# A change to a kernel

A Trainium2 kernel in raw Bass for eight cores. Each change is traced through the code before it is run; then its result is given, and at the end why.

## The inputs

From the reference program:

~~~python
kernel_name = 'mk_seq_postln_d1_jaxref_1024_9ee564'
~~~

The reference program's inputs, by name, type and shape, before any split over the cores:

~~~text
L0_attn_x: float32 [8, 2048, 1024]
L0_attn_W_DQ: float32 [1024, 256]
L0_attn_W_UQ: float32 [256, 1024]
L0_attn_W_QR: float32 [256, 512]
L0_attn_W_DKV: float32 [1024, 256]
L0_attn_W_UK: float32 [256, 1024]
L0_attn_W_UV: float32 [256, 1024]
L0_attn_W_KR: float32 [1024, 32]
L0_attn_W_O: float32 [1024, 1024]
L0_ffn_W_fc: float32 [4096, 1024]
L0_ffn_b_fc: float32 [4096]
L0_ffn_A_fc: float32 [16, 1024]
L0_ffn_B_fc: float32 [4096, 16]
L0_ffn_W_proj: float32 [1024, 4096]
L0_ffn_b_proj: float32 [1024]
L0_ffn_A_proj: float32 [16, 4096]
L0_ffn_B_proj: float32 [1024, 16]
~~~

## The kernel

This version passes the check below. Parts that the changes do not touch are left out, as marked.

~~~python
import itertools
import math
import numpy as np
import concourse.bass as bass
import concourse.mybir as mybir
from concourse.bass_utils import run_bass_kernel_spmd
F32 = mybir.dt.float32
F16 = mybir.dt.float16
BF16 = mybir.dt.bfloat16
I8 = mybir.dt.int8
AF = mybir.ActivationFunctionType
ALU = mybir.AluOpType
AXX = mybir.AxisListType.X
S = 2048
D = 1024
H = 16
DH = 64
DHR = 32
DL = 256
DQK = DH + DHR
FF = 4096
RL = 16
MAGIC = 12582912.0
ISQ = 1.0 / math.sqrt(float(DQK))
TC = 256
NTC = S // TC
HI = math.exp(80.0 * ISQ)
LO = math.exp(-80.0 * ISQ)
NPAIR = 8
def pair_units():
    units = []
    for qb in range(4):
        for kt in range(4 * qb + 1):
            units.append((qb, [kt]))
        units += [(qb, [4 * qb + 3, 4 * qb + 1]), (qb, [4 * qb + 2])]
    return units
TILES = pair_units()
NU = len(TILES)
NG = NU * NPAIR
QB_END = [sum(1 for qb, _ in TILES if qb <= b) for b in range(4)]
LAG = 5
NPT = 8
NK = 64
def parts(u):
    qb, kts = TILES[u]
    out, o = [], 0
    for kt in kts:
        qlo = max(512 * qb, 128 * kt)
        out.append((kt, qlo, 512 * qb + 512 - qlo, o))
        o += out[-1][2]
    return out
def width(u):
    return sum(n for _, _, n, _ in parts(u))
def diagonal(u):
    qb, kts = TILES[u]
    return 128 * sum(kt >= 4 * qb for kt in kts)
CLIPS = list(itertools.accumulate(
    (diagonal(g % NU) > 0) + (width(g % NU) > diagonal(g % NU)) for g in range(NG)))
SCALE_AT = NG - 26
def block_end(n):
    return NU * (n // 4) + QB_END[n % 4] - 1
LN_AT = {block_end(n) + LAG: n for n in range(4 * NPAIR)}
EXP_AT = {g + 1: n for g, n in LN_AT.items()}
NORM_AT = {g + 2: n for g, n in LN_AT.items()}
NEXT_AT = (5, 12, 18, 29)
def score_items():
    items = []
    for c in range(NPAIR):
        for u in range(NU):
            items.append(("unit", NU * c + u, 0))
            if u in NEXT_AT and c + 1 < NPAIR:
                items.append(("next", c + 1, NEXT_AT.index(u)))
            if NU * c + u == SCALE_AT + 8:
                items.append(("scale", 0, 0))
    return items
ITEMS = score_items()
def build():
    nc = bass.Bass("TRN2", target_bir_lowering=False)
    def din(name, shape):
        return nc.dram_tensor(name, list(shape), F32, kind="ExternalInput")
# ... lines 81 to 100 left out
    out = nc.dram_tensor("out", [D, S], F32, kind="ExternalOutput")
    base = (nc.sbuf_base + 63) // 64 * 64
    def at(name, shape, dtype, off):
        size = shape[1] * mybir.dt.size(dtype)
        assert off % 32 == 0 and base + off + size <= nc.sbuf_top, name
        return nc.alloc_sbuf_tensor_at(name, list(shape), dtype, offset=base + off)
    XA = at("XA", [128, 8 * S], BF16, 0)
    def xa(i, tok, n):
        c = 4096 * (tok // 512) + 512 * i + tok % 512
        return XA[:, c:c + n]
    WQR = at("WQR", [128, 4 * H * DHR], BF16, 139776)
    WUV = at("WUV", [128, 2 * D], BF16, 143872)
    WDQ = at("WDQ", [128, 8 * DL], BF16, 147968)
    WDKV = at("WDKV", [128, 8 * DL], BF16, 152064)
    WKR = at("WKR", [128, 16 * DHR], BF16, 156160)
    RC = at("RC", [128, S], BF16, 157184)
    RDm = at("RDm", [128, S], BF16, 161280)
    RT = [at("RT%d" % i, [128, 512], BF16, 165376 + 1024 * i) for i in range(2)]
    CQ = at("CQ", [128, 2 * S], BF16, 32768)
    CKV = at("CKV", [128, 2 * S], BF16, 40960)
    QRt = at("QRt", [128, 4 * S], BF16, 49152)
    WUQ = at("WUQ", [128, 2 * D], BF16, 65536)
    WUK = at("WUK", [128, 2 * D], BF16, 69632)
    KRt = at("KRt", [32, S], BF16, 193024)
    QK = [at("QK%d" % b, [128, 4 * S], BF16, 73728 + 16384 * b) for b in range(2)]
    QH = [[QK[b][:, 2048 * i:2048 * i + 2048] for i in range(2)] for b in range(2)]
    KH = [[QK[b][:, 4096 + 2048 * i:6144 + 2048 * i] for i in range(2)] for b in range(2)]
    VP = at("VP", [128, 16 * D], BF16, 106496)
    PTB = [at("PT%d" % i, [128, 1024], BF16, 139264 + 2048 * i) for i in range(NPT)]
    RD = [at("RD%d" % i, [128, 512], F32, 155648 + 2048 * i) for i in range(2)]
    STG = at("STG", [128, 4096], F32, 176640)
    WOB = at("WOB", [128, 8 * D], BF16, 193024)
    TRI = at("TRI", [128, 512], BF16, 209408)
    ONES = at("ONES", [128, 64], BF16, 176128)
    QX = [at("QX%d" % i, [128, 1024], F32, 163840 + 4096 * i) for i in range(3)]
    XR = [at("XR%d" % i, [128, 4096], F32, 32768 + 16384 * i) for i in range(3)]
    AFT = at("AFT", [128, 1024], BF16, 81920)
    APT = at("APT", [128, 1024], BF16, 83968)
    BSF = at("BSF", [128, 1024], BF16, 86016)
    BSP = at("BSP", [128, 1024], BF16, 88064)
    RTF = at("RTF", [128, 32 * D], BF16, 90112)
    RTP = [at("RTP%d" % i, [128, 4096], BF16, o) for i, o in
           enumerate([163840, 49152, 57344, 65536, 73728, 32768, 40960, 155648])]
    YB = [at("YB%d" % i, [128, 512], BF16, 155648 + 1024 * i) for i in range(2)]
    YQ = [at("YQ%d" % i, [128, 512], BF16, 157696 + 1024 * i) for i in range(2)]
    MBC = at("MBC", [128, 512], F32, 159744)
    RSC = at("RSC", [128, 512], F32, 161792)
    UPt = at("UPt", [128, TC], BF16, 172032)
    PTMP = [at("PTMP%d" % i, [128, TC], F32, 172544 + 1024 * i) for i in range(2)]
    TSQ = [at("TSQ%d" % i, [128, TC], BF16, 174592 + 512 * i) for i in range(2)]
    UO = at("UO", [128, 512], BF16, 175616)
    UZ = [at("UZ%d" % r, [128, 512], BF16, 185856 + 1024 * r) for r in range(4)]
    HH = at("HH", [128, 32 * TC], BF16, 193024)
    OST = [at("OST%d" % i, [128, TC], F32, 176640 + 1024 * i) for i in range(4)]
    OSX = [at("OSX%d" % i, [128, TC], F32, 193024 + 1024 * i) for i in range(8)]
    MB2 = at("MB2", [128, TC], F32, 180736)
    RS2 = at("RS2", [128, TC], F32, 181760)
    MXW = at("MXW", [128, 64], F32, 210432)
    MXT = at("MXT", [1, 256], F32, 159744)
    MX1 = at("MX1", [1, 64], F32, 211328)
    MXR = at("MXR", [128, 2], F32, 211584)
    SML = at("SML", [128, 16], F32, 211616)
    ONERF = at("ONERF", [1, 128], F32, 211680)
    ONEM = at("ONEM", [128, 128], BF16, 212192)
    BFCS = at("BFCS", [128, 32], F32, 212448)
    BPRS = at("BPRS", [128, 8], F32, 212576)
    MAGC = at("MAGC", [128, 1], F32, 212608)
    BIG = nc.alloc_psum_tensor("BIG", [128, 1024], F32)
    PSD = [nc.alloc_psum_tensor("PSD%d" % i, [128, 1024], F32) for i in range(2)]
    PSB = [PSD[0][:, 0:512], PSD[0][:, 512:1024], PSD[1][:, 0:512], PSD[1][:, 512:1024]] + \
        [nc.alloc_psum_tensor("PS%d" % i, [128, 512], F32) for i in (4, 5)]
    BK = [PSB[0], PSB[1], PSB[2], PSB[3], PSB[4], PSB[5], BIG[:, 0:512], BIG[:, 512:1024]]
    OB = [PSB[4], BIG[:, 0:512]]
    DB = [PSB[5], BIG[:, 512:1024]]
    UPB = [BK[0], BK[2], BK[3], BK[1], BK[4]]
    DNB = [BK[4], BK[5], BK[1]]
    sem = nc.alloc_semaphore
# ... lines 178 to 201 left out
    s_ax = sem("s_ax")
    d_x2 = [sem("d_x2_%d" % i) for i in range(4)]
    s_mxr = sem("s_mxr")
    d_mx = sem("d_mx")
    s_mx1 = sem("s_mx1")
    s_smm = sem("s_smm")
    s_sml = sem("s_sml")
    d_wo = sem("d_wo")
    s_wom = sem("s_wom")
    s_y = sem("s_y")
    d_qw = [sem("d_qw%d" % i) for i in range(7)]
    s_q1 = sem("s_q1")
    s_q1v = sem("s_q1v")
    s_q2 = sem("s_q2")
    s_yc = sem("s_yc")
    s_sq1 = sem("s_sq1")
    s_st1 = sem("s_st1")
    s_l1 = sem("s_l1")
    s_l1n = sem("s_l1n")
    s_l1r = sem("s_l1r")
    s_sub = sem("s_sub")
    s_xt = sem("s_xt")
    d_bias = sem("d_bias")
    d_ad = sem("d_ad")
    s_um = sem("s_um")
# ... lines 227 to 244 left out
    for stage, nb in (("A", 0), ("A", 1), ("B", 0), ("A", 2), ("B", 1), ("A", 3), ("B", 2), ("B", 3)):
# ... lines 246 to 251 left out
    ON_ACT = ("kv", "q", "v")
    ON_DVE = ("kr", "qr", "qs")
    acts = list(itertools.accumulate(1 if g[0] in ON_ACT else 0 for g in groups))
    dves = list(itertools.accumulate(1 if g[0] in ON_DVE else 0 for g in groups))
    def evicted(e, j):
        kind, nb, _ = groups[j]
        if kind in ON_ACT:
            e.wait_ge(s_eva, acts[j])
        elif kind in ON_DVE:
            e.wait_ge(s_evd, dves[j])
        elif kind == "pq":
            e.wait_ge(s_qcp, nb + 1)
        else:
            e.wait_ge(s_kcp, nb + 1)
    def piece(k):
        if k < 32:
            return wFCr[128 * k:128 * k + 128, :], RTF[:, 1024 * k:1024 * k + 1024], 0
        r = (k - 32) % 4
        return (wPRr[128 * (k - 32):128 * (k - 32) + 128, :],
                RTP[(k - 32) // 4][:, 1024 * r:1024 * r + 1024], 3)
    BUF = [k % 7 if k < 28 else k % 4 for k in range(NK)]
    USE = [BUF[:k + 1].count(BUF[k]) for k in range(NK)]
    def slot_of(k):
        b = BUF[k]
        return STG[:, 1024 * b:1024 * b + 1024] if b < 4 else QX[b - 4][:, :]
    def landed(e, k):
        e.wait_ge(d_qw[BUF[k]], 16 * USE[k])
    def quant_upto(dc):
        return min(NK, 53 + 3 * dc)
    def normal_of(s):
        return (s - 10) // 8, (s - 10) % 8
    def qk_of(b, i, nb):
        return QK[b][64 * i:64 * i + 64, :].rearrange("p (k h t) -> p k h t", k=2, h=2)[
            :, :, i, 512 * nb:512 * nb + 512]
    def released(e, j):
        kind, a, nb = ITEMS[j]
        if kind == "unit":
            e.wait_ge(s_exp, a + 1)
        elif kind == "next":
            e.wait_ge(s_qcp, 4 * a + nb + 1)
            e.wait_ge(s_kcp, 4 * a + nb + 1)
        else:
            e.wait_ge(s_sml, 1)
    def heads2(t, a, b):
        return t[:, 0:1024].rearrange("p (h x) -> p h x", h=2)[:, :, a:b]
    def y2(t, dc):
        return xa(dc, TC * t, TC)
    def sp(e):
        e.dma_start(BFCS[:, :], bFC[:, :]).then_inc(d_bias, 16)
# ... lines 301 to 305 left out
        def rotary(c):
            e.wait_ge(s_qro, 13 + c // 2)
            for i, lo in ((0, 64), (1, 32)):
                h = 2 * c + i
                e.dma_start(QK[c % 2][lo:lo + 32, 2048 * i:2048 * i + 2048],
                            QRt[32 * (h % 4):32 * (h % 4) + 32,
                                2048 * (h // 4):2048 * (h // 4) + 2048]).then_inc(d_qr[c % 2], 16)
# ... lines 313 to 317 left out
        e.wait_ge(s_mxr, 2)
        e.dma_start(MXT[0:1, 0:256], MXR[:, 0:2]).then_inc(d_mx, 16)
        e.wait_ge(s_ax, 64)
        for k in range(NK):
            if USE[k] > 1:
                e.wait_ge(s_q2, k - BUF[:k][::-1].index(BUF[k]))
            e.dma_start(slot_of(k), piece(k)[0]).then_inc(d_qw[BUF[k]], 16)
        for n in range(8 * NTC):
            t, dc = n // 8, n % 8
            e.wait_ge(s_o2, n + 1)
            src = OSX[dc] if t == NTC - 1 else OST[n % 4]
            e.dma_start(out[128 * dc:128 * dc + 128, TC * t:TC * t + TC],
                        src[:, 0:TC]).then_inc(d_out[n % 4], 16)
        for i in range(4):
            e.wait_ge(d_out[i], 16 * 2 * NTC)
    def pool(e):
        def load(dst, src, done):
            e.dma_start(dst, src).then_inc(done, 16)
# ... lines 336 to 350 left out
        for ci in range(64):
            mat = wFCr if ci < 32 else wPRr
            j = ci % 32
            if ci >= 4:
                e.wait_ge(s_ax, ci - 3)
            e.dma_start(STG[:, 1024 * (ci % 4):1024 * (ci % 4) + 1024],
                        mat[128 * j:128 * j + 128, :]).then_inc(d_ax[ci % 4], 16)
            if ci >= 40 and ci % 2 == 0 and ci < 56:
                ds = (ci - 40) // 2
                if ds == 0:
                    e.wait_ge(d_kr[0], 32)
                    e.wait_ge(d_kr[1], 32)
                e.dma_start(WOB[:, 1024 * ds:1024 * ds + 1024],
                            wOr[128 * ds:128 * ds + 128, :]).then_inc(d_wo, 16)
        e.wait_ge(s_kcp, 4 * NPAIR)
        e.wait_ge(s_qcp, 4 * NPAIR)
        e.wait_ge(d_qr[1], 32 * 4)
        for i in range(12):
            nb, o = i // 4, 1024 * (i % 4)
            e.wait_ge(s_qk, NU * (NPAIR - 1) + NU * i // 13)
            e.dma_start(XR[nb][:, o:o + 1024],
                        xP[:, 4096 * nb + o:4096 * nb + o + 1024]).then_inc(d_x2[nb], 16)
        for dst, src in ((AFT, aFCp), (APT, aPRp), (BSF, bFCp), (BSP, bPRp)):
            e.wait_ge(s_qk, NG - 6)
            e.dma_start(dst[:, :], src[:, :]).then_inc(d_ad, 16)
        e.wait_ge(s_xt, 8)
        for o in range(0, 4096, 1024):
            e.dma_start(XR[0][:, o:o + 1024], xP[:, 12288 + o:13312 + o]).then_inc(d_x2[3], 16)
    def pe(e):
        for k, (kind, nb, m) in enumerate(groups):
# ... lines 381 to 398 left out
            else:
# ... lines 400 to 419 left out
                for l, (lhs, rhs) in enumerate(pairs):
                    mm = e.matmul(bank[:, 0:512], lhs, rhs, start=(l == 0), stop=(l == 1))
            mm.then_inc(s_mm0, 1)
        def scores(g, slot):
            c, u = g // NU, g % NU
            for i, rows in ((0, 96), (1, 128)):
                for kt, qlo, ext, at in parts(u):
                    for hf in range(2):
                        mm = e.matmul(
                            PSD[slot][64 * hf:64 * hf + 64, 512 * i + at:512 * i + at + ext],
                            KH[c % 2][i][0:rows, 128 * kt + 64 * hf:128 * kt + 64 * hf + 64],
                            QH[c % 2][i][0:rows, qlo:qlo + ext], start=True, stop=True)
            mm.then_inc(s_qk, 1)
        def produce(c, nb, slot):
            for k, (w, x) in enumerate(((WUQ, CQ), (WUK, CKV))):
                for l in range(2):
                    for i in range(2):
                        o = D * l + 128 * c + 64 * i
                        mm = e.matmul(PSD[slot][64 * i:64 * i + 64, 512 * k:512 * k + 512],
                                      w[:, o:o + 64],
                                      x[:, 2048 * l + 512 * nb:2048 * l + 512 * nb + 512],
                                      start=(l == 0), stop=(l == 1))
            mm.then_inc(s_prd, 1)
        def attend(g):
            c, u = g // NU, g % NU
# ... lines 445 to 457 left out
            for kt, qlo, ext, at in parts(u):
                lq = qlo - 512 * qb
                for i in range(2):
                    mm = e.matmul(DB[n % 2][64 * i:64 * i + 64, lq:lq + ext], ONES[:, :],
                                  PTB[g % NPT][:, 512 * i + at:512 * i + at + ext],
                                  start=first, stop=last)
            mm.then_inc(s_pv, 1)
        e.wait_ge(s_zero, 4)
        e.wait_ge(s_ones, 1)
        e.wait_ge(s_eva, acts[-1])
        e.wait_ge(s_evd, dves[-1])
        for j, (kind, a, nb) in enumerate(ITEMS):
# ... lines 470 to 477 left out
            if kind == "unit":
                scores(a, j % 2)
                if a >= LAG and (j + 1 == len(ITEMS) or ITEMS[j + 1][0] != "next"):
                    attend(a - LAG)
            elif kind == "next":
                produce(a, nb, j % 2)
                attend(ITEMS[j - 1][1] - LAG)
            else:
                e.wait_ge(s_mx1, 16)
                e.matmul(PSD[j % 2][:, 0:6], ONERF[0:1, :], MX1[0:1, 32:38], start=True,
# ... lines 488 to 490 left out
        def sums(s):
            nb, ds = s // 8, s % 8
            bank = 4 + 2 * (nb % 2)
            if ds == 0:
                if nb < 2:
                    e.wait_ge(s_nrm, 4 * NPAIR - 1 + nb)
                elif nb >= 2:
                    e.wait_ge(s_l1, 3 * (nb - 1))
            e.wait_ge(s_yc, s + 1)
            e.matmul(BK[bank][:, 0:512], ONEM[:, :], YB[s % 2][:, :],
                     start=(ds == 0), stop=(ds == 7))
            e.wait_ge(s_sq1, s + 1)
            e.matmul(BK[bank + 1][:, 0:512], ONEM[:, :], YQ[s % 2][:, :],
                     start=(ds == 0), stop=(ds == 7)).then_inc(s_st1, 1)
        def adapt(nb):
            if nb == 0:
                e.wait_ge(d_ad, 16 * 4)
                e.wait_ge(s_l1, 9)
            e.wait_ge(s_xt, 8 * nb + 8)
            for i in range(8):
                mm = e.matmul(BK[4 if nb == 0 else 3][:, 0:512], AFT[:, 128 * i:128 * i + 128],
                              xa(i, 512 * nb, 512), start=(i == 0), stop=(i == 7))
            mm.then_inc(s_um, 1)
        e.wait_ge(d_wo, 16 * 8)
        for s in range(32):
            nb, ds = s // 8, s % 8
            if ds == 0:
                e.wait_ge(s_nrm, 4 * NPAIR - 3 + nb)
            if s >= 4:
                e.wait_ge(s_y, s - 3)
            else:
                e.wait_ge(s_exp, NG)
            for hc in range(8):
                mm = e.matmul(BK[s % 4][:, 0:512],
                              WOB[:, 1024 * ds + 128 * hc:1024 * ds + 128 * hc + 128],
                              xa(hc, 512 * nb, 512), start=(hc == 0), stop=(hc == 7))
            mm.then_inc(s_wom, 1)
            if s >= 2:
                sums(s - 2)
# ... lines 530 to 533 left out
        def statistics(t, dc):
            n = 8 * t + dc
            if dc == 0:
                if t:
                    e.wait_ge(s_l2, 3 * t)
                else:
                    e.wait_ge(s_l1, 12)
            e.wait_ge(s_y2, n + 1)
            e.matmul(BK[6][:, 0:TC], ONEM[:, :], y2(t, dc),
                     start=(dc == 0), stop=(dc == 7))
            e.wait_ge(s_sq2, n + 1)
            e.matmul(BK[7][:, 0:TC], ONEM[:, :], TSQ[n % 2][:, 0:TC],
                     start=(dc == 0), stop=(dc == 7)).then_inc(s_stm, 1)
        def up(t, oc):
            k = 32 * t + oc
            if t == 0:
                e.wait_ge(s_q2, oc + 1)
            if oc == 0:
                e.wait_ge(s_uo, 5 + 4 * (t // 2) if t else 1)
                e.wait_ge(s_xt, 8 * (t // 2) + 8)
                if t:
                    e.wait_ge(s_upt, t)
                else:
                    e.wait_ge(s_y, 32)
            if t and oc in (3, 4):
                e.wait_ge(s_pa, 8 * t - 5 + oc)
            if oc >= 5:
                e.wait_ge(s_gelu, k - 4)
            for i in range(8):
                e.matmul(UPB[oc % 5][:, 0:TC], RTF[:, 1024 * oc + 128 * i:1024 * oc + 128 * i + 128],
                         xa(i, TC * t, TC), start=(i == 0), stop=False)
            q, r, o = oc // 4, oc % 4, TC * (t % 2)
            if t:
                lhs, rhs = BSF[:, 128 * q:128 * q + 128], UZ[r][:, o:o + TC]
            else:
                rows = slice(32 * r, 32 * r + 16)
                lhs, rhs = BSF[rows, 128 * q:128 * q + 128], UO[rows, o:o + TC]
            e.matmul(UPB[oc % 5][:, 0:TC], lhs, rhs, start=False, stop=True).then_inc(s_fc, 1)
        def down(t, dc):
            n = 8 * t + dc
            if t == 0:
                e.wait_ge(s_q2, 32 + 4 * dc + 4)
            if dc >= 3:
                e.wait_ge(s_pa, n - 2)
            elif dc < 2 and t:
                e.wait_ge(s_pa, n - 1)
            for f in range(32):
# ... lines 581 to 584 left out
        def adapter(t, dc):
            e.wait_ge(s_upt, t + 1)
            e.matmul(DNB[dc % 3][:, 0:TC], BSP[:, 128 * dc:128 * dc + 128], UPt[:, 0:TC],
                     start=False, stop=True).then_inc(s_pr, 1)
        for t in range(NTC):
            for oc in range(32):
                up(t, oc)
                if t and oc == 1:
                    statistics(t - 1, 7)
            e.wait_ge(s_gelu, 32 * t + 30)
            down(t, 0)
            e.wait_ge(s_gelu, 32 * t + 32)
            for f in range(32):
                j = f % 4
                mm = e.matmul(BK[0][32 * j:32 * j + 32, 0:TC], APT[:, 32 * f:32 * f + 32],
                              HH[:, TC * f:TC * f + TC], start=(f < 4), stop=(f >= 28))
            mm.then_inc(s_upm, 1)
            down(t, 1)
            adapter(t, 0)
# ... lines 604 to 613 left out
    def act(e):
        def logarithm(n):
            e.wait_ge(s_pv, block_end(n) + 1)
            if n >= 2:
                e.wait_ge(s_nrm, n - 1)
            e.activation(RD[n % 2][:, :], DB[n % 2][:, 0:512], AF.Ln).then_inc(s_dln, 1)
        def reciprocal(n):
            e.wait_ge(s_dln, n + 1)
            e.activation(RD[n % 2][:, :], RD[n % 2][:, :], AF.Exp, scale=-1.0).then_inc(s_rd, 1)
        def deviation(nb):
            e.wait_ge(s_l1, 3 * nb + 3)
            e.activation(RSC[:, :], RSC[:, :], AF.Ln).then_inc(s_l1n, 1)
            e.wait_ge(s_l1n, nb + 1)
            e.activation(RSC[:, :], RSC[:, :], AF.Exp, scale=-0.5).then_inc(s_l1r, 1)
        for k, (kind, nb, m) in enumerate(groups):
            bank = BK[k % 8]
            if kind in ON_ACT or kind == "pq":
                e.wait_ge(s_mm0, k + 1)
            if kind in ("kv", "q"):
                dst = CKV if kind == "kv" else CQ
                e.copy(dst[:, 2048 * m + 512 * nb:2048 * m + 512 * nb + 512],
                       bank[:, 0:512]).then_inc(s_eva, 1)
            elif kind == "v":
                o = D * (4 * nb + m // 2) + 512 * (m % 2)
                e.copy(VP[:, o:o + 512], bank[:, 0:512]).then_inc(s_eva, 1)
            elif kind == "pq":
                e.copy(QH[0][0][0:64, 512 * nb:512 * nb + 512], bank[0:64, 0:512])
                e.copy(QH[0][1][64:128, 512 * nb:512 * nb + 512],
                       bank[64:128, 0:512]).then_inc(s_qcp, 1)
        for j, (kind, a, nb) in enumerate(ITEMS):
            if kind == "unit":
                ext = width(a % NU)
                e.wait_ge(s_qk, a + 1)
                if a >= NPT:
                    e.wait_ge(s_pv, a - NPT + 1)
                e.activation(heads2(PTB[a % NPT], 0, ext), heads2(PSD[j % 2], 0, ext), AF.Exp,
                             scale=ISQ).then_inc(s_exp, 1)
                if a in LN_AT:
                    logarithm(LN_AT[a])
                if a in EXP_AT:
                    reciprocal(EXP_AT[a])
            elif kind == "next":
                e.wait_ge(s_prd, 4 * a + nb - 3)
                e.copy(qk_of(a % 2, 0, nb), PSD[j % 2][0:64, 0:1024].rearrange(
                    "p (k t) -> p k t", k=2)).then_inc(s_qcp, 1)
        logarithm(4 * NPAIR - 1)
        reciprocal(4 * NPAIR - 1)
        e.wait_ge(s_sml, 1)
        for s in range(32):
            nb, ds = s // 8, s % 8
            if s >= 7:
                sl = slot_of(s)
                landed(e, s)
                e.activation(sl, sl, AF.Identity, bias=MAGC[:, 0:1],
                             scale=SML[:, 0:1]).then_inc(s_q1, 1)
            y = XR[nb % 3][:, 512 * ds:512 * ds + 512]
            e.wait_ge(s_y, s + 1)
            if s == 0:
                e.wait_ge(s_nrm, 4 * NPAIR)
            if s >= 2:
                e.wait_ge(s_st1, s - 1)
            e.copy(YB[s % 2][:, :], y).then_inc(s_yc, 1)
            e.activation(YQ[s % 2][:, :], y, AF.Square).then_inc(s_sq1, 1)
            if s in (9, 17, 25):
                deviation(nb - 1)
        deviation(3)
        def deviations(t):
            e.wait_ge(s_l2, 3 * t + 3)
            e.activation(RS2[:, :], RS2[:, :], AF.Ln).then_inc(s_ln, 1)
            e.wait_ge(s_ln, t + 1)
            e.activation(RS2[:, :], RS2[:, :], AF.Exp, scale=-0.5).then_inc(s_rs, 1)
        e.wait_ge(d_bias, 32)
        for t in range(NTC):
            for oc in range(32):
                k = 32 * t + oc
                e.wait_ge(s_fc, k + 1)
                if t:
                    e.wait_ge(s_pr, 8 * t)
                e.activation(HH[:, TC * oc:TC * oc + TC], UPB[oc % 5][:, 0:TC], AF.Gelu,
                             bias=BFCS[:, oc:oc + 1], scale=SML[:, 2:3]).then_inc(s_gelu, 1)
            if t:
                deviations(t - 1)
            for dc in range(8):
# ... lines 697 to 700 left out
                e.activation(PTMP[n % 2][:, 0:TC], DNB[dc % 3][:, 0:TC],
                             AF.Identity, bias=BPRS[:, dc:dc + 1],
                             scale=SML[:, 5:6]).then_inc(s_pa, 1)
                e.wait_ge(s_y2, n + 1)
                if n >= 2:
# ... lines 706 to 709 left out
    def dve(e):
        def round_piece(k):
            landed(e, k)
            e.tensor_scalar(slot_of(k), slot_of(k), SML[:, 0:1] if k < 32 else SML[:, 3:4], MAGIC,
                            ALU.mult, ALU.add).then_inc(s_q1v, 1)
        def integers(k):
            if 7 <= k < 32:
                e.wait_ge(s_q1, k - 6)
            else:
                e.wait_ge(s_q1v, k + 1 if k < 7 else k - 24)
            e.tensor_scalar(piece(k)[1], slot_of(k), MAGIC, None,
                            ALU.subtract).then_inc(s_q2, 1)
        def quant_step(k):
            if 32 <= k < NK:
                round_piece(k)
            if k:
                integers(k - 1)
        e.memset(ONES[:, :], 1.0).then_inc(s_ones, 1)
        for b in range(2):
            e.memset(QK[b][0:32, 2048:4096], 0.0).then_inc(s_zero, 1)
            e.memset(QK[b][0:32, 6144:8192], 0.0).then_inc(s_zero, 1)
        e.memset(MAGC[:, :], MAGIC)
        e.memset(ONEM[:, :], 1.0 / 1024.0)
        e.memset(ONERF[0:1, :], 1.0)
# ... lines 734 to 741 left out
        for k, (kind, nb, m) in enumerate(groups):
            bank = BK[k % 8]
            tok = slice(512 * nb, 512 * nb + 512)
            if kind in ON_DVE or kind == "pk":
                e.wait_ge(s_mm0, k + 1)
            if kind == "kr":
# ... lines 748 to 751 left out
                keys += 1
                e.tensor_mul(RT[0][0:32, :], bank[0:32, 0:512], RC[0:32, tok])
                e.tensor_mul(RT[1][0:32, :], bank[32:64, 0:512], RDm[32:64, tok]).then_inc(s_evd, 1)
                e.wait_ge(s_evd, dves[k])
                e.tensor_add(KRt[0:32, tok], RT[0][0:32, :], RT[1][0:32, :]).then_inc(s_kro, 1)
            elif kind == "qr":
                e.wait_ge(s_kro, keys)
                if queries:
                    e.wait_ge(s_qro, queries)
                queries += 1
                e.tensor_mul(RT[0][:, :], bank[:, 0:512], RC[:, tok]).then_inc(s_evd, 1)
            elif kind == "qs":
                e.tensor_mul(RT[1][:, :], bank[:, 0:512], RDm[:, tok]).then_inc(s_evd, 1)
                e.wait_ge(s_evd, dves[k])
                e.tensor_add(QRt[:, 2048 * m:2048 * m + 2048][:, tok], RT[0][:, :],
                             RT[1][:, :]).then_inc(s_qro, 1)
            elif kind == "pk":
                e.tensor_copy(KH[0][0][0:64, tok], bank[0:64, 0:512])
                e.tensor_copy(KH[0][1][64:128, tok], bank[64:128, 0:512]).then_inc(s_kcp, 1)
        def absmax(ci):
            e.wait_ge(d_ax[ci % 4], 16 * (ci // 4 + 1))
            e.tensor_reduce(MXW[:, ci:ci + 1], STG[:, 1024 * (ci % 4):1024 * (ci % 4) + 1024],
                            AXX, ALU.max, apply_absolute_value=True).then_inc(s_ax, 1)
        def normalise(n):
            c, qb = n // 4, n % 4
            e.wait_ge(s_rd, n + 1)
            e.tensor_mul(xa(c, 512 * qb, 512), OB[n % 2][:, 0:512], RD[n % 2][:, :]).then_inc(s_nrm, 1)
        def scale(m):
            c = 8 * m
            n = 8 * m
# ... lines 782 to 790 left out
            e.tensor_scalar(MX1[0:1, c + 2:c + 3], MX1[0:1, c + 2:c + 3], -1.0, 2.0, ALU.mult,
                            ALU.add).then_inc(s_mx1, 1)
            e.wait_ge(s_mx1, n + 4)
            e.tensor_mul(MX1[0:1, c + 1:c + 2], MX1[0:1, c + 1:c + 2],
                         MX1[0:1, c + 2:c + 3]).then_inc(s_mx1, 1)
            e.wait_ge(s_mx1, n + 5)
            for j, (src, f) in enumerate(((c + 1, 127.0), (c + 1, 254.0), (c, 1.0 / 127.0))):
                e.tensor_scalar(MX1[0:1, 32 + 3 * m + j:33 + 3 * m + j], MX1[0:1, src:src + 1], f,
                                None, ALU.mult).then_inc(s_mx1, 1)
        def moments(nb):
            bank = 4 + 2 * (nb % 2)
            e.wait_ge(s_st1, 8 * nb + 8)
            e.tensor_copy(MBC[:, :], BK[bank][:, 0:512]).then_inc(s_l1, 1)
            e.wait_ge(s_l1, 3 * nb + 1)
            e.wait_ge(s_xt, 8 * nb)
            e.tensor_mul(RSC[:, :], MBC[:, :], MBC[:, :]).then_inc(s_l1, 1)
            e.wait_ge(s_l1, 3 * nb + 2)
            e.scalar_tensor_tensor(RSC[:, :], BK[bank + 1][:, 0:512], 1e-5, RSC[:, :], ALU.add,
                                   ALU.subtract).then_inc(s_l1, 1)
        def factor(nb):
            e.wait_ge(s_um, nb + 1)
            if nb == 0:
                e.tensor_scalar(UO[:, :], BK[4][:, 0:512], SML[:, 1:2], None,
                                ALU.mult).then_inc(s_uo, 1)
            else:
                for r in range(4):
                    rows = slice(32 * r, 32 * r + 32)
                    e.tensor_scalar(UZ[r][rows, :], BK[3][rows, 0:512], SML[rows, 1:2], None,
                                    ALU.mult).then_inc(s_uo, 1)
        e.wait_ge(d_w["tri"], 16)
        for j, (kind, g, _) in enumerate(ITEMS):
            if j + 1 < len(ITEMS):
                then, c, nb = ITEMS[j + 1]
                if then == "next":
                    e.wait_ge(s_prd, 4 * c + nb - 3)
                    e.tensor_copy(qk_of(c % 2, 1, nb), PSD[(j + 1) % 2][64:128, 0:1024].rearrange(
                        "p (k t) -> p k t", k=2)).then_inc(s_kcp, 1)
                elif then == "scale":
                    e.wait_ge(s_smm, 1)
                    e.tensor_copy(SML[:, 0:6], PSD[(j + 1) % 2][:, 0:6]).then_inc(s_sml, 1)
            if kind != "unit":
                continue
# ... lines 833 to 838 left out
            if lo:
                e.scalar_tensor_tensor(heads2(pt, 0, lo), heads2(pt, 0, lo), LO,
                                       TRI[:, 0:2 * lo].rearrange("p (h x) -> p h x", h=2),
                                       ALU.max, ALU.min).then_inc(s_clip, 1)
            if ext > lo:
                e.tensor_scalar(heads2(pt, lo, ext), heads2(pt, lo, ext), HI, LO, ALU.min,
                                ALU.max).then_inc(s_clip, 1)
            if g % 4 == 1 and g < 256:
# ... lines 847 to 852 left out
            if g in (SCALE_AT, SCALE_AT + 4):
                scale((g - SCALE_AT) // 4)
            if SCALE_AT + 12 <= g and g % 2 == 0:
                if g == SCALE_AT + 12:
                    e.wait_ge(s_sml, 1)
                round_piece((g - SCALE_AT - 12) // 2)
        normalise(4 * NPAIR - 1)
        for s in range(42):
            nb, ds = s // 8, s % 8
            if s < 32:
                y = XR[nb % 3][:, 512 * ds:512 * ds + 512]
                if ds == 0:
                    e.wait_ge(d_x2[nb], 16 * 4)
                e.wait_ge(s_wom, s + 1)
                e.tensor_add(y, BK[s % 4][:, 0:512], y).then_inc(s_y, 1)
            mb, md = normal_of(s)
            if 0 <= mb < 4:
                y = XR[mb % 3][:, 512 * md:512 * md + 512]
                if md == 0:
                    e.wait_ge(s_l1r, mb + 1)
                e.tensor_sub(y, y, MBC[:, :]).then_inc(s_sub, 1)
            if s == 0:
                e.wait_ge(s_pv, NG)
            quant_step(s)
            if 0 <= mb < 4:
                e.wait_ge(s_sub, 8 * mb + md + 1)
                e.tensor_mul(xa(md, 512 * mb, 512), y, RSC[:, :]).then_inc(s_xt, 1)
            if s in (9, 17, 25, 33):
                moments(nb - 1)
            if s == 31:
                factor(0)
        def centre(t, dc):
            n = 8 * t + dc
            if t < NTC - 1:
                if n >= 4:
                    e.wait_ge(d_out[n % 4], 16 * (n // 4))
                o = OST[n % 4]
            else:
                o = OSX[dc]
            e.tensor_sub(o[:, 0:TC], y2(t, dc), MB2[:, :]).then_inc(s_o1, 1)
        def divide(t, dc):
            n = 8 * t + dc
            if dc == 0:
                e.wait_ge(s_rs, t + 1)
            e.wait_ge(s_o1, n + 1)
            o = OST[n % 4] if t < NTC - 1 else OSX[dc]
            e.tensor_mul(o[:, 0:TC], o[:, 0:TC], RS2[:, :]).then_inc(s_o2, 1)
        kq = 42
        for t in range(NTC):
            if t == 0:
                while kq <= quant_upto(-1):
                    quant_step(kq)
                    kq += 1
            e.wait_ge(s_upm, t + 1)
            if t:
                e.wait_ge(s_pr, 8 * t)
            e.tensor_scalar(UPt[:, 0:TC], BK[0][:, 0:TC], SML[:, 4:5], None,
                            ALU.mult).then_inc(s_upt, 1)
            for dc in range(8):
                n = 8 * t + dc
                if t == 0:
                    while kq <= quant_upto(dc):
                        quant_step(kq)
                        kq += 1
                e.wait_ge(s_pa, n + 1)
                if t and dc == 0:
# ... lines 919 to 926 left out
                if dc == 5 and t == 0:
# ... lines 928 to 930 left out
                    for r in range(4):
                        rows = slice(32 * r, 32 * r + 32)
                        e.tensor_copy(UZ[r][rows, :], UO[rows, :]).then_inc(s_uo, 1)
            if t:
                divide(t - 1, 7)
                e.wait_ge(s_o2, 8 * t)
            e.wait_ge(s_stm, 8 * t + 8)
            e.tensor_copy(MB2[:, :], BK[6][:, 0:TC]).then_inc(s_l2, 1)
            e.wait_ge(s_l2, 3 * t + 1)
            e.tensor_mul(RS2[:, :], MB2[:, :], MB2[:, :]).then_inc(s_l2, 1)
            e.wait_ge(s_l2, 3 * t + 2)
            e.scalar_tensor_tensor(RS2[:, :], BK[7][:, 0:TC], 1e-5, RS2[:, :], ALU.add,
                                   ALU.subtract).then_inc(s_l2, 1)
        for dc in range(8):
            centre(NTC - 1, dc)
        for dc in range(8):
            divide(NTC - 1, dc)
    with nc.Block("main") as blk:
# ... lines 949 to 952 left out
        blk.gpsimd(pool)
    return nc
_HOST_CACHE = {}
def _host_constants():
# ... lines 957 to 969 left out
    tri = np.tile(tri, (1, 4))
# ... lines 971 to 979 left out
    def beside(a):
        a = f32(a)
        return f32(a.reshape(-1, 128, a.shape[1]).transpose(1, 0, 2).reshape(128, -1))
# ... lines 983 to 1025 left out
~~~

## The check

Each version is built for the chip and then run in the instruction-level simulator with its race detector on. The run must end, and the outputs must be finite and agree with the reference within bounds. A version can fail by a data race, a semaphore race, a deadlock, NaN or inf, wrong values, a read of memory that it has not written, or a refusal by the build. The simulator fills memory that was never written with NaN and refuses most reads of bytes that still belong to an earlier tile. The race detector takes semaphore waits and drains, with what follows from them, as order. Queue order serves between TensorE's matmuls and transposes, except in the row-tile case below; on another engine it does not order a compute instruction's write after an earlier compute instruction's read, whatever the distance. It also counts as data races, when nothing orders them, two engines on one PSUM bank and 32-partition quadrant, reads included; two matmuls from different row tiles of one tiling mode into one bank and quadrant; and two Pool instructions in which different Q7 cores both read or both write the same 16 partitions, the cores being counted from each operand's start partition. A wait on an engine's compute instruction covers its earlier compute instructions. Most reads of SBUF or PSUM bytes last written under another tensor's name are refused, padding included.

## Change 1, to the kernel above

~~~diff
--- before.py
+++ after.py
@@ -143,8 +143,7 @@
            enumerate([163840, 49152, 57344, 65536, 73728, 32768, 40960, 155648])]
     YB = [at("YB%d" % i, [128, 512], BF16, 155648 + 1024 * i) for i in range(2)]
     YQ = [at("YQ%d" % i, [128, 512], BF16, 157696 + 1024 * i) for i in range(2)]
-    MBC = at("MBC", [128, 512], F32, 159744)
-    RSC = at("RSC", [128, 512], F32, 161792)
+    RSC = [at("RSC%d" % i, [128, 512], F32, 159744 + 2048 * i) for i in range(2)]
     UPt = at("UPt", [128, TC], BF16, 172032)
     PTMP = [at("PTMP%d" % i, [128, TC], F32, 172544 + 1024 * i) for i in range(2)]
     TSQ = [at("TSQ%d" % i, [128, TC], BF16, 174592 + 512 * i) for i in range(2)]
@@ -209,7 +208,7 @@
     d_wo = sem("d_wo")
     s_wom = sem("s_wom")
     s_y = sem("s_y")
-    d_qw = [sem("d_qw%d" % i) for i in range(7)]
+    d_qw = [sem("d_qw%d" % i) for i in range(15)]
     s_q1 = sem("s_q1")
     s_q1v = sem("s_q1v")
     s_q2 = sem("s_q2")
@@ -269,17 +268,24 @@
         r = (k - 32) % 4
         return (wPRr[128 * (k - 32):128 * (k - 32) + 128, :],
                 RTP[(k - 32) // 4][:, 1024 * r:1024 * r + 1024], 3)
-    BUF = [k % 7 if k < 28 else k % 4 for k in range(NK)]
+    BUF = [k % 7 for k in range(32)] + [7, 8, 9, 10, 0, 1, 2, 3, 11, 12, 13, 14] + \
+        [k % 4 for k in range(44, NK)]
     USE = [BUF[:k + 1].count(BUF[k]) for k in range(NK)]
+    ON_SCALAR = range(7, 38)
     def slot_of(k):
         b = BUF[k]
-        return STG[:, 1024 * b:1024 * b + 1024] if b < 4 else QX[b - 4][:, :]
+        if b < 4:
+            return STG[:, 1024 * b:1024 * b + 1024]
+        if b < 7:
+            return QX[b - 4][:, :]
+        return XR[1 + (b - 7) // 4][:, 1024 * ((b - 7) % 4):1024 * ((b - 7) % 4) + 1024]
     def landed(e, k):
         e.wait_ge(d_qw[BUF[k]], 16 * USE[k])
     def quant_upto(dc):
-        return min(NK, 53 + 3 * dc)
+        return min(NK, 56 + 3 * dc)
     def normal_of(s):
-        return (s - 10) // 8, (s - 10) % 8
+        md = {3: [0], 4: [1], 5: [2], 6: [3], 7: [4, 5], 0: [6, 7]}.get(s % 8, [])
+        return (s - 9) // 8, md if s >= 11 else []
     def qk_of(b, i, nb):
         return QK[b][64 * i:64 * i + 64, :].rearrange("p (k h t) -> p k h t", k=2, h=2)[
             :, :, i, 512 * nb:512 * nb + 512]
@@ -321,6 +327,8 @@
         for k in range(NK):
             if USE[k] > 1:
                 e.wait_ge(s_q2, k - BUF[:k][::-1].index(BUF[k]))
+            if BUF[k] in (7, 11):
+                e.wait_ge(s_xt, 16 if BUF[k] == 7 else 24)
             e.dma_start(slot_of(k), piece(k)[0]).then_inc(d_qw[BUF[k]], 16)
         for n in range(8 * NTC):
             t, dc = n // 8, n % 8
@@ -494,8 +502,8 @@
             if ds == 0:
                 if nb < 2:
                     e.wait_ge(s_nrm, 4 * NPAIR - 1 + nb)
-                elif nb >= 2:
-                    e.wait_ge(s_l1, 3 * (nb - 1))
+                else:
+                    e.wait_ge(s_sub, 8 * (nb - 1))
             e.wait_ge(s_yc, s + 1)
             e.matmul(BK[bank][:, 0:512], ONEM[:, :], YB[s % 2][:, :],
                      start=(ds == 0), stop=(ds == 7))
@@ -505,10 +513,10 @@
         def adapt(nb):
             if nb == 0:
                 e.wait_ge(d_ad, 16 * 4)
-                e.wait_ge(s_l1, 9)
+                e.wait_ge(s_l1, 6)
             e.wait_ge(s_xt, 8 * nb + 8)
             for i in range(8):
-                mm = e.matmul(BK[4 if nb == 0 else 3][:, 0:512], AFT[:, 128 * i:128 * i + 128],
+                mm = e.matmul(BK[5 if nb == 0 else 3][:, 0:512], AFT[:, 128 * i:128 * i + 128],
                               xa(i, 512 * nb, 512), start=(i == 0), stop=(i == 7))
             mm.then_inc(s_um, 1)
         e.wait_ge(d_wo, 16 * 8)
@@ -537,7 +545,7 @@
                 if t:
                     e.wait_ge(s_l2, 3 * t)
                 else:
-                    e.wait_ge(s_l1, 12)
+                    e.wait_ge(s_sub, 32)
             e.wait_ge(s_y2, n + 1)
             e.matmul(BK[6][:, 0:TC], ONEM[:, :], y2(t, dc),
                      start=(dc == 0), stop=(dc == 7))
@@ -557,6 +565,8 @@
                     e.wait_ge(s_y, 32)
             if t and oc in (3, 4):
                 e.wait_ge(s_pa, 8 * t - 5 + oc)
+            elif oc == 4:
+                e.wait_ge(s_sub, 24)
             if oc >= 5:
                 e.wait_ge(s_gelu, k - 4)
             for i in range(8):
@@ -621,10 +631,11 @@
             e.wait_ge(s_dln, n + 1)
             e.activation(RD[n % 2][:, :], RD[n % 2][:, :], AF.Exp, scale=-1.0).then_inc(s_rd, 1)
         def deviation(nb):
-            e.wait_ge(s_l1, 3 * nb + 3)
-            e.activation(RSC[:, :], RSC[:, :], AF.Ln).then_inc(s_l1n, 1)
+            rsc = RSC[nb % 2]
+            e.wait_ge(s_l1, 2 * nb + 2)
+            e.activation(rsc[:, :], rsc[:, :], AF.Ln).then_inc(s_l1n, 1)
             e.wait_ge(s_l1n, nb + 1)
-            e.activation(RSC[:, :], RSC[:, :], AF.Exp, scale=-0.5).then_inc(s_l1r, 1)
+            e.activation(rsc[:, :], rsc[:, :], AF.Exp, scale=-0.5).then_inc(s_l1r, 1)
         for k, (kind, nb, m) in enumerate(groups):
             bank = BK[k % 8]
             if kind in ON_ACT or kind == "pq":
@@ -658,14 +669,16 @@
                     "p (k t) -> p k t", k=2)).then_inc(s_qcp, 1)
         logarithm(4 * NPAIR - 1)
         reciprocal(4 * NPAIR - 1)
+        def round_piece(k):
+            sl = slot_of(k)
+            landed(e, k)
+            e.activation(sl, sl, AF.Identity, bias=MAGC[:, 0:1],
+                         scale=SML[:, 0:1] if k < 32 else SML[:, 3:4]).then_inc(s_q1, 1)
         e.wait_ge(s_sml, 1)
         for s in range(32):
             nb, ds = s // 8, s % 8
-            if s >= 7:
-                sl = slot_of(s)
-                landed(e, s)
-                e.activation(sl, sl, AF.Identity, bias=MAGC[:, 0:1],
-                             scale=SML[:, 0:1]).then_inc(s_q1, 1)
+            if s in (10, 18, 26):
+                deviation((s - 10) // 8)
             y = XR[nb % 3][:, 512 * ds:512 * ds + 512]
             e.wait_ge(s_y, s + 1)
             if s == 0:
@@ -674,9 +687,11 @@
                 e.wait_ge(s_st1, s - 1)
             e.copy(YB[s % 2][:, :], y).then_inc(s_yc, 1)
             e.activation(YQ[s % 2][:, :], y, AF.Square).then_inc(s_sq1, 1)
-            if s in (9, 17, 25):
-                deviation(nb - 1)
+            if s >= 3:
+                round_piece(s + 4)
         deviation(3)
+        round_piece(36)
+        round_piece(37)
         def deviations(t):
             e.wait_ge(s_l2, 3 * t + 3)
             e.activation(RS2[:, :], RS2[:, :], AF.Ln).then_inc(s_ln, 1)
@@ -713,17 +728,16 @@
             e.tensor_scalar(slot_of(k), slot_of(k), SML[:, 0:1] if k < 32 else SML[:, 3:4], MAGIC,
                             ALU.mult, ALU.add).then_inc(s_q1v, 1)
         def integers(k):
-            if 7 <= k < 32:
+            if k in ON_SCALAR:
                 e.wait_ge(s_q1, k - 6)
             else:
-                e.wait_ge(s_q1v, k + 1 if k < 7 else k - 24)
+                e.wait_ge(s_q1v, k + 1 if k < 7 else k - 30)
             e.tensor_scalar(piece(k)[1], slot_of(k), MAGIC, None,
                             ALU.subtract).then_inc(s_q2, 1)
         def quant_step(k):
-            if 32 <= k < NK:
+            if k < NK:
                 round_piece(k)
-            if k:
-                integers(k - 1)
+            integers(k - 1)
         e.memset(ONES[:, :], 1.0).then_inc(s_ones, 1)
         for b in range(2):
             e.memset(QK[b][0:32, 2048:4096], 0.0).then_inc(s_zero, 1)
@@ -798,19 +812,27 @@
                 e.tensor_scalar(MX1[0:1, 32 + 3 * m + j:33 + 3 * m + j], MX1[0:1, src:src + 1], f,
                                 None, ALU.mult).then_inc(s_mx1, 1)
         def moments(nb):
-            bank = 4 + 2 * (nb % 2)
+            bank, rsc = 4 + 2 * (nb % 2), RSC[nb % 2]
             e.wait_ge(s_st1, 8 * nb + 8)
-            e.tensor_copy(MBC[:, :], BK[bank][:, 0:512]).then_inc(s_l1, 1)
-            e.wait_ge(s_l1, 3 * nb + 1)
-            e.wait_ge(s_xt, 8 * nb)
-            e.tensor_mul(RSC[:, :], MBC[:, :], MBC[:, :]).then_inc(s_l1, 1)
-            e.wait_ge(s_l1, 3 * nb + 2)
-            e.scalar_tensor_tensor(RSC[:, :], BK[bank + 1][:, 0:512], 1e-5, RSC[:, :], ALU.add,
+            if nb >= 2:
+                e.wait_ge(s_xt, 8 * nb - 8)
+            e.tensor_mul(rsc[:, :], BK[bank][:, 0:512], BK[bank][:, 0:512]).then_inc(s_l1, 1)
+            e.wait_ge(s_l1, 2 * nb + 1)
+            e.scalar_tensor_tensor(rsc[:, :], BK[bank + 1][:, 0:512], 1e-5, rsc[:, :], ALU.add,
                                    ALU.subtract).then_inc(s_l1, 1)
+        def centred(nb, md):
+            y = XR[nb % 3][:, 512 * md:512 * md + 512]
+            if md == 0:
+                e.wait_ge(s_l1r, nb + 1)
+            e.tensor_sub(y, y, BK[4 + 2 * (nb % 2)][:, 0:512]).then_inc(s_sub, 1)
+        def normal(nb, md):
+            y = XR[nb % 3][:, 512 * md:512 * md + 512]
+            e.wait_ge(s_sub, 8 * nb + md + 1)
+            e.tensor_mul(xa(md, 512 * nb, 512), y, RSC[nb % 2][:, :]).then_inc(s_xt, 1)
         def factor(nb):
             e.wait_ge(s_um, nb + 1)
             if nb == 0:
-                e.tensor_scalar(UO[:, :], BK[4][:, 0:512], SML[:, 1:2], None,
+                e.tensor_scalar(UO[:, :], BK[5][:, 0:512], SML[:, 1:2], None,
                                 ALU.mult).then_inc(s_uo, 1)
             else:
                 for r in range(4):
@@ -857,30 +879,43 @@
                     e.wait_ge(s_sml, 1)
                 round_piece((g - SCALE_AT - 12) // 2)
         normalise(4 * NPAIR - 1)
-        for s in range(42):
+        for s in range(32):
             nb, ds = s // 8, s % 8
-            if s < 32:
-                y = XR[nb % 3][:, 512 * ds:512 * ds + 512]
-                if ds == 0:
-                    e.wait_ge(d_x2[nb], 16 * 4)
-                e.wait_ge(s_wom, s + 1)
-                e.tensor_add(y, BK[s % 4][:, 0:512], y).then_inc(s_y, 1)
-            mb, md = normal_of(s)
-            if 0 <= mb < 4:
-                y = XR[mb % 3][:, 512 * md:512 * md + 512]
-                if md == 0:
-                    e.wait_ge(s_l1r, mb + 1)
-                e.tensor_sub(y, y, MBC[:, :]).then_inc(s_sub, 1)
+            y = XR[nb % 3][:, 512 * ds:512 * ds + 512]
+            if ds == 0:
+                e.wait_ge(d_x2[nb], 16 * 4)
+            e.wait_ge(s_wom, s + 1)
+            e.tensor_add(y, BK[s % 4][:, 0:512], y).then_inc(s_y, 1)
+            mb, mds = normal_of(s)
+            for md in mds:
+                centred(mb, md)
             if s == 0:
                 e.wait_ge(s_pv, NG)
-            quant_step(s)
-            if 0 <= mb < 4:
-                e.wait_ge(s_sub, 8 * mb + md + 1)
-                e.tensor_mul(xa(md, 512 * mb, 512), y, RSC[:, :]).then_inc(s_xt, 1)
-            if s in (9, 17, 25, 33):
-                moments(nb - 1)
+            if s < 3:
+                for k in ((0, 1, 2), (3, 4), (5, 6))[s]:
+                    integers(k)
+            elif s >= 4:
+                integers(s + 3)
+            for md in mds:
+                normal(mb, md)
+            if s in (9, 17, 25):
+                moments((s - 9) // 8)
             if s == 31:
                 factor(0)
+        for md in (6, 7):
+            centred(2, md)
+        integers(35)
+        for md in (6, 7):
+            normal(2, md)
+        moments(3)
+        integers(36)
+        for k in range(38, 45):
+            quant_step(k)
+        for md in range(0, 8, 2):
+            centred(3, md)
+            centred(3, md + 1)
+            normal(3, md)
+            normal(3, md + 1)
         def centre(t, dc):
             n = 8 * t + dc
             if t < NTC - 1:
@@ -897,7 +932,7 @@
             e.wait_ge(s_o1, n + 1)
             o = OST[n % 4] if t < NTC - 1 else OSX[dc]
             e.tensor_mul(o[:, 0:TC], o[:, 0:TC], RS2[:, :]).then_inc(s_o2, 1)
-        kq = 42
+        kq = 45
         for t in range(NTC):
             if t == 0:
                 while kq <= quant_upto(-1):
~~~

### Trace

1. Hunks in order.
- MBC is dropped. RSC becomes two [128,512] F32 tensors at 159744 and 161792.
- `d_qw` grows from 7 to 15 semaphores.
- BUF, USE, ON_SCALAR, `slot_of`, `quant_upto` and `normal_of` change. Slots 7..10 are quarters of XR1 and slots 11..14 are quarters of XR2.
- SP waits on s_xt for slots 7 and 11.
- `sums` waits on s_sub. `adapt(0)` waits for s_l1 6 and writes BK[5].
- `statistics(0)` waits s_sub 32. `up(0,4)` waits s_sub 24.
- `deviation` uses RSC[nb%2] and two s_l1 counts per block.
- ACT rounds pieces 7..37. DVE rounds 0..6 and 38..63.
- `moments` squares the PSUM mean directly, `centred` subtracts from PSUM, and `factor(0)` reads BK[5].
- The DVE loop is rewritten. `kq` starts at 45.

2. Space. RSC0 takes exactly MBC's bytes and RSC1 takes the old RSC's. MXT shares 159744, and RSC0 is written whole by `moments(0)` before any read. No new bytes are used.

3. Slots. k=28..31 use 0..3, k=32..35 use 7..10, k=36..39 use 0..3, k=40..43 use 11..14, and k=44 uses 0. For k=36 the previous user is 28, so SP waits s_q2 >= 29. For k=44 it is 36, so s_q2 >= 37. Each `d_qw` has one transfer in flight, because a reload follows the last integers of that slot.

4. Is XR1 free at k=32? SP waits s_xt >= 16. `normal_of(24)` gives ((24-9)//8, [6,7]) = (1,[6,7]), so the 16th s_xt is `normal(1,7)` at s=24. ACT's reads of XR1 finished before `deviation(1)`, which `centred(1,0)` waits for by s_l1r. XR2 waits s_xt >= 24, which is `normal(2,7)` after the loop, in the same way. Closed.

5. RTP[0] (163840..172032) lies over QX0 and QX1. Does anything order `integers(32)` after the reads by `integers(25)` and `integers(26)`? Those sit at s=22 and 23. `integers(32)` waits s_q1 >= 26, which is ACT's round of 32. That waited for the load, and the load waited for s_xt 16. At s=24 `integers(27)` precedes `normal(1,7)`, so that wait covers all three QX slots. Closed by `e.wait_ge(s_xt, 16 if BUF[k] == 7 else 24)`.

6. RTP[1] and RTP[2] cover XR1, where 32..35 were staged. `integers(36)` waits s_q1 >= 30. `round_piece(36)` follows `deviation(3)`, which waits s_l1 >= 8 from `moments(3)`, and DVE issued `integers(35)` before that. Ordered.
RTP[3] over slots 11 and 12: `integers(44)` waits s_q1v >= 14. The count is 7 for 0..6, then 38 gives 8 and 44 gives 14. That own-engine wait covers `integers(42)` and earlier, so the reads of 40 and 41 are done. RTP[4] at 48 and later is covered likewise.
RTP[5] over XR0 starts with `integers(52)`, which waits for round 52, issued after `normal(3,7)`. RTP[7] over YB, YQ and RSC starts at 60, later still.

7. Rounding trips. ACT at s=3 rounds 7 (s_q1=1) and DVE at s=4 runs `integers(7)`, waiting 1. ACT at s=28 rounds 32, needing DVE s=24 only. ACT at s=31 rounds 35 (29), and `integers(35)` after the loop waits 29. 36 and 37 give 30 and 31, and `integers(37)` waits 31 inside `quant_step(38)`. The scale column is SML[:,3:4] from 32 onwards on both engines. At s=0 `integers(0..2)` writes RTF after `e.wait_ge(s_pv, NG)`, with rounds 0..6 done in the ITEMS loop. No cycle appears.

8. Moments. s=9, 17, 25 give nb=0, 1, 2, waiting s_st1 8, 16, 24. PE runs `sums(23)` at s=25, which needs s_yc 24 from ACT s=23. `deviation` at ACT s=10, 18, 26 waits s_l1 2, 4, 6, and `centred(nb,0)` comes at s=11, 19, 27. `moments(2)` waits s_xt 8 before overwriting RSC0, and `moments(3)` waits 16 for RSC1. `moments(3)` needs s_st1 32. The calls for the last sums are left out, in lines the diff does not touch.

9. PSUM reuse. Bank 4 is now read until s_sub 8. `sums(16)`, on PE at s=18, waits for 8, met at DVE s=16. `sums(24)` waits 16, met at s=24, and protects bank 6. While nb=0 is centred from bank 4, PE writes 6 and 7. Bank 5 is last read by `moments(2)`'s second instruction, s_l1=6, for which `adapt(0)` waits. Bank 4 is next written by `up(0,4)`, behind s_sub 24. Banks 6 and 7 are next written by `statistics(0)`, behind s_sub 32. `factor(0)` reads bank 5 before `up(0,0)` passes s_uo 1, and `down(0,1)` comes later. Every pair is ordered.

10. XR accesses. `centred` overwrites XR after ACT's copy and square, held by s_l1r. `normal` waits for its own s_sub count. xa of block nb is overwritten after PE's WOB matmuls of that block, since s_wom 12 is met at s=11. Pool reloads XR0 after s_xt 8.

11. Tail. `quant_upto(-1)`=53, so steps 45..53 run first. `down(0,0)` needs 36 and `down(0,7)` needs 64. dc=0, 1, 2, 3 reach 56, 59, 62, 64, so all is written by dc=3. UZ over STG is written at dc=5 or later.

12. Operand legality: `e.tensor_mul(rsc[:, :], BK[bank][:, 0:512], BK[bank][:, 0:512])` has two PSUM tensor inputs. The Trainium skill's PSUM page says a VectorE instruction may take at most one, and that with two, trn2 reads the second as zeros with no error. On that reading the square becomes 0 and the variance becomes E[y²]+1e-5. The size of the error is mean² over variance. For rows of 1024 values whose mean is near zero it is around a thousandth, halved by the -0.5 power. The input distribution is left out. The other new PSUM operands stand singly: `centred` has XR and PSUM, and `scalar_tensor_tensor` has one PSUM input. Whether the builder refuses the pair is not shown; the Trainium skill names no refusal.

13. Weighing. The slot moves, counts, WAR pairs and bank reuses all close. The riskiest new reuse is bank 4, read by `centred(2, ...)` until late and closed by `e.wait_ge(s_sub, 24)`. The one remaining doubt is the two-PSUM square. It would be met first as a build refusal, or else as a small numeric shift that the bounds may absorb. The forecast is a pass, with a refusal as the main alternative.

Verdict before the run: it passes the check (chance of passing: 57 in 100).

### Result

The version was refused by the build.

~~~text
AssertionError: tensor_tensor: in0 and in1 cannot both be in PSUM; an instruction reads at most one non-scalar input from PSUM (copy one to SBUF first)
  line 1012, in kernel: nc = build()
  line 985, in build: blk.vector(dve)
  line 902, in dve: moments((s - 9) // 8)
  line 819, in moments: e.tensor_mul(rsc[:, :], BK[bank][:, 0:512], BK[bank][:, 0:512]).then_inc(s_l1, 1)
~~~

## Trying a fix

Step 12 of the trace already found this fault: the message refuses `in0` and `in1` both in PSUM at the square inside `moments`, reached from line 902. A repair must put the mean in SBUF first; copying it into `rsc` needs no new tensor but makes three `s_l1` counts per block.

~~~diff
--- before.py
+++ after.py
@@ -514,5 +514,5 @@
             if nb == 0:
                 e.wait_ge(d_ad, 16 * 4)
-                e.wait_ge(s_l1, 6)
+                e.wait_ge(s_l1, 9)
             e.wait_ge(s_xt, 8 * nb + 8)
             for i in range(8):
@@ -633,5 +633,5 @@
         def deviation(nb):
             rsc = RSC[nb % 2]
-            e.wait_ge(s_l1, 2 * nb + 2)
+            e.wait_ge(s_l1, 3 * nb + 3)
             e.activation(rsc[:, :], rsc[:, :], AF.Ln).then_inc(s_l1n, 1)
             e.wait_ge(s_l1n, nb + 1)
@@ -817,6 +817,8 @@
             if nb >= 2:
                 e.wait_ge(s_xt, 8 * nb - 8)
-            e.tensor_mul(rsc[:, :], BK[bank][:, 0:512], BK[bank][:, 0:512]).then_inc(s_l1, 1)
-            e.wait_ge(s_l1, 2 * nb + 1)
+            e.tensor_copy(rsc[:, :], BK[bank][:, 0:512]).then_inc(s_l1, 1)
+            e.wait_ge(s_l1, 3 * nb + 1)
+            e.tensor_mul(rsc[:, :], BK[bank][:, 0:512], rsc[:, :]).then_inc(s_l1, 1)
+            e.wait_ge(s_l1, 3 * nb + 2)
             e.scalar_tensor_tensor(rsc[:, :], BK[bank + 1][:, 0:512], 1e-5, rsc[:, :], ALU.add,
                                    ALU.subtract).then_inc(s_l1, 1)
~~~

The product now reads one PSUM operand and one SBUF operand, and each step on `rsc` waits for the one before. `deviation` waits for 3, 6, 9 and 12, and `adapt(0)` for 9, the last read of bank 5. No bytes are added and `rsc` is still first written behind the `s_xt` wait. The main risk is a second fault that the refusal hid in the new reuses or in left-out lines. Chance of passing: 82 in 100.

The patched version passed the check.

The run confirms that one PSUM input per product, with the renumbered `s_l1` waits, passes the check; the patched version was not run on a chip. The patch cures the fault and gives up only the direct square from PSUM. "A repair must put the mean in SBUF first" is too strong: an `AF.Square` activation on ScalarE from the bank into `rsc` takes one PSUM input, and was not tried.

## Why change 1 failed

The rule that decides the case is that one VectorE instruction takes at most one non-scalar input from PSUM. The build states it, and the Trainium skill's PSUM page gives the same limit. Naming the same bytes twice earns no exemption. Before the change, `e.tensor_copy(MBC[:, :], BK[bank][:, 0:512])` put the mean in SBUF, and the square read `MBC` twice; the change removed both.

On a chip. The build refuses this version, so no program exists and nothing reaches a chip.

The trace in hindsight. Step 12 found the deciding line and quoted the one-input limit, then treated a breach as a small numeric shift. It wrote "Whether the builder refuses the pair is not shown" and estimated an error of about a thousandth, assuming rows with a mean near zero. That estimate was beside the point, since no version with this line gets built.

Step 13 then ranked a pass above the refusal. The check's own text lists a refusal by the build as a failure. A plain breach of an operand rule, met at the first call of `moments` whatever the timing of the engines, should have outranked the steps that closed. The old `MBC` copy in the same hunk was a further sign, because it had kept the square's inputs in SBUF.

Steps 3, 6 and 9, on the slots, the `RTP` reuses and the banks, hold for the failing version. The patched version keeps their order; only the `s_l1` counts rise to three per block, so `adapt(0)` waits for 9 where step 9 has 6. Step 7's "needing DVE s=24 only" is too narrow: that is what the load of piece 32 needs, but ACT at s=28 also waits for `s_y` 29, from DVE at s=28, before that round. No cycle follows, since `integers(32)` comes at s=29.

To carry over. When a change drops an SBUF copy and lets a VectorE instruction read PSUM directly, count the PSUM tensor inputs of that instruction, the same bank named twice counting as two. More than one is grounds to forecast a refusal, not a tolerable error.
